# Packed 26-row Gram blocks in place of 32-row quadrants: transposed-input layout, stationary operand, block evacuation and its semaphore counts

A Trainium2 kernel in raw Bass, reviewed for correctness before it was run.

## The reference

~~~python
import numpy as np
import jax
import jax.numpy as jnp
def _softmax(x, axis=-1):
    return jax.nn.softmax(x, axis=axis)
def _gelu(x):
    return jax.nn.gelu(x, approximate=True)
def _silu(x):
    return jax.nn.silu(x)
def _sigmoid(x):
    return jax.nn.sigmoid(x)
def _layernorm(x, axis=-1, eps=1e-05):
    m = jnp.mean(x, axis=axis, keepdims=True)
    v = jnp.var(x, axis=axis, keepdims=True)
    return (x - m) / jnp.sqrt(v + eps)
def _scatter_add(tgt, idx, src, axis=0):
    return tgt.at[idx].add(src)
def _segment_sum(src, seg, n):
    return jax.ops.segment_sum(src, seg, n)
kernel_name = 'mk_rec_standalone_d1_rec_r8_b642ab'
def setup_inputs(seed: int=0):
    np.random.seed(seed)
    _w = jnp.asarray
    def _rec_inputs():
        import jax
        import jax.numpy as jnp
        _rk = jax.random.key(seed)
        r_embeddings = 8.78143e-05 + 1.00007 * jax.random.normal(jax.random.fold_in(_rk, 1), (2048, 27, 128), jnp.float32)
        return r_embeddings
    r_embeddings = _rec_inputs()
    def _L0_rec_setup():
        import jax, jax.numpy as jnp
        import numpy as np
        NUM_FEATURES = 27
        FEATURE_DIM = 128
        BATCH = 2048
        _TRIU_I, _TRIU_J = np.triu_indices(NUM_FEATURES, k=1)
        key = jax.random.key(seed)
        embeddings = jax.random.normal(key, (BATCH, NUM_FEATURES, FEATURE_DIM), dtype=jnp.float32)
        return {'embeddings': embeddings}
    _L0_rec_all = _L0_rec_setup()
    _L0_rec_in = {k: v for k, v in _L0_rec_all.items() if k in ()}
    del _L0_rec_all
    return {'r_embeddings': r_embeddings}
def reference(r_embeddings):
    import jax
    import jax.numpy as jnp
    def _L0_rec_ref(embeddings):
        import jax, jax.numpy as jnp
        import numpy as np
        NUM_FEATURES = 27
        FEATURE_DIM = 128
        BATCH = 2048
        _TRIU_I, _TRIU_J = np.triu_indices(NUM_FEATURES, k=1)
        B = embeddings.shape[0]
        interactions = jnp.einsum('bfd,bgd->bfg', embeddings, embeddings)
        flat_interactions = interactions[:, _TRIU_I, _TRIU_J]
        flat_embeddings = embeddings.reshape(B, -1)
        return jnp.concatenate([flat_embeddings, flat_interactions], axis=1)
    y = _L0_rec_ref(r_embeddings)
    return y
_drawn_inputs = setup_inputs
def setup_inputs(seed=0):
    import zlib
    import numpy as np
    out = dict(_drawn_inputs(seed))
    spreads = {}
    factors = {}
    for name, (base, spread) in spreads.items():
        noise = np.random.default_rng([zlib.crc32(name.encode()), seed]).standard_normal(out[name].shape)
        drawn = base * np.exp(spread * noise) if base else spread * noise
        out[name] = jnp.asarray(drawn.astype(out[name].dtype))
    for name, factor in factors.items():
        out[name] = (out[name] * factor).astype(out[name].dtype)
    return out
~~~

## The kernel before

This version passed the check below.

~~~python
from contextlib import ExitStack
import concourse.bass as bass
from concourse import mybir
F32 = mybir.dt.float32
ALU = mybir.AluOpType
P = 128
QUAD = 32
GROUP = P // QUAD
TILES_PER_SUPER = 4
BANK = 512
def build(nc, x, out):
    batches, feats, dim = x.shape
    assert dim == P and feats <= QUAD and batches % (P * TILES_PER_SUPER) == 0
    flat = feats * dim
    n_pairs = feats * (feats - 1) // 2
    firsts = feats - 1
    used = P - QUAD + firsts
    supers = batches // (P * TILES_PER_SUPER)
    assert supers >= 2
    groups = P // GROUP
    units = 4
    gram_unit = groups // units
    assert gram_unit * P == 2 * BANK
    tr_cut = [(feats * u + units - 1) // units for u in range(units + 1)]
    turn_cut = [(firsts * u + units - 1) // units for u in range(units + 1)]
    pair_at = [f * firsts - f * (f - 1) // 2 for f in range(feats)]
    fills = TILES_PER_SUPER * units + units
    with ExitStack() as ctx:
        def sb(name, shape):
            return ctx.enter_context(nc.sbuf_tensor(name, shape, F32))
        def sem(name):
            return ctx.enter_context(nc.semaphore(name))
        ident = sb("ident", [P, P])
        tile_x = [sb(f"tile_x{s}", [P, feats, dim]) for s in range(TILES_PER_SUPER)]
        xT = [sb(f"xT{s}", [P, P, QUAD]) for s in range(2)]
        gram = sb("gram", [P, TILES_PER_SUPER * groups, firsts])
        pairs = sb("pairs", [P, GROUP, n_pairs])
        tr_ps = [ctx.enter_context(nc.psum_tensor(f"tr_ps{s}", [P, 2, BANK // P, P], F32)) for s in range(2)]
        gram_ps = [ctx.enter_context(nc.psum_tensor(f"gram_ps{s}", [P, gram_unit, P], F32)) for s in range(2)]
        ident_zero = sem("ident_zero")
        consts_ready = sem("consts_ready")
        first_chunk = [sem(f"first_chunk{u}") for u in range(units)]
        x_loaded = [sem(f"x_loaded{s}") for s in range(TILES_PER_SUPER)]
        x_stored = [sem(f"x_stored{s}") for s in range(TILES_PER_SUPER)]
        tr_filled = sem("tr_filled")
        tr_copied = [sem(f"tr_copied{s}") for s in range(2)]
        gram_filled = sem("gram_filled")
        gram_copied = [sem(f"gram_copied{s}") for s in range(2)]
        pairs_stored = sem("pairs_stored")
        last_pairs_stored = sem("last_pairs_stored")
        pairs_free = sem("pairs_free")
        def rows(ap, tile):
            return ap[bass.ds(tile * P, P)]
        def halves(u):
            f0, f1 = tr_cut[u], tr_cut[u + 1]
            mid = f0 + (f1 - f0) // 2
            return (f0, mid), (mid, f1)
        def tr_fill(i, pos):
            return pos % 2, fills // 2 * i + pos // 2
        def turn_pos(final):
            return TILES_PER_SUPER * units if final else fills + 1
        def wait_pairs(eng, i, final):
            for u in (units - 2, units - 1):
                slot, uses = tr_fill(i, turn_pos(final) + u)
                eng.wait_ge(tr_copied[slot], 2 * (uses + 1))
        def pair_rows(i):
            dst = out[bass.ds(i * (P * TILES_PER_SUPER), P * TILES_PER_SUPER)]
            return dst.rearrange("(t b) n -> t b n", b=GROUP)[:, :, flat:flat + n_pairs]
        block = ctx.enter_context(nc.Block())
        @block.sync
        def _(sp):
            def load(tile, slot):
                sp.dma_start(tile_x[slot][:], rows(x, tile)).then_inc(x_loaded[slot], 16)
            def store(tile, slot):
                dst = rows(out, tile)[:, 0:flat].rearrange("p (f d) -> p f d", f=feats)
                sp.dma_start(dst, tile_x[slot][:]).then_inc(x_stored[slot], 16)
            for u in range(units):
                f0, f1 = tr_cut[u], tr_cut[u + 1]
                sp.dma_start(tile_x[0][:, f0:f1, :], x[0:P, f0:f1, :]).then_inc(first_chunk[u], 16)
            for s in range(1, TILES_PER_SUPER):
                load(s, s)
            for u in range(units):
                sp.wait_ge(first_chunk[u], 16)
            store(0, 0)
            with sp.Fori(0, supers - 1) as i:
                for m in range(1, TILES_PER_SUPER + 1):
                    slot, before = m % TILES_PER_SUPER, m - 1
                    sp.wait_ge(x_loaded[slot], 16 * i + 16)
                    store(4 * i + m, slot)
                    sp.wait_ge(tr_filled, fills * i + 4 * before + 4)
                    sp.wait_ge(x_stored[before], 16 * i + 16)
                    load(4 * i + m + 3, before)
            for m in range(1, TILES_PER_SUPER):
                sp.wait_ge(x_loaded[m], 16 * supers)
                store(4 * (supers - 1) + m, m)
            wait_pairs(sp, supers - 1, True)
            sp.dma_start(pair_rows(supers - 1), pairs[:]).then_inc(last_pairs_stored, 16)
            sp.wait_ge(last_pairs_stored, 16)
            for s in range(TILES_PER_SUPER):
                sp.wait_ge(x_stored[s], 16 * supers)
        @block.gpsimd
        def _(pool):
            nc.gpsimd.memset(ident[:], 0.0).then_inc(ident_zero, 1)
            pool.wait_ge(ident_zero, 1)
            nc.gpsimd.affine_select(out=ident[:], in_=ident[:], compare_op=ALU.not_equal, fill=1.0, base=0,
                                    pattern=[[-1, P]], channel_multiplier=1).then_inc(consts_ready, 1)
            for s in range(2):
                nc.gpsimd.memset(xT[s][:, :, feats:QUAD], 0.0).then_inc(consts_ready, 1)
            pool.sem_inc(pairs_free, 1)
            with pool.Fori(0, supers - 1) as i:
                wait_pairs(pool, i, False)
                pool.dma_start(pair_rows(i), pairs[:]).then_inc(pairs_stored, 16)
                pool.wait_ge(pairs_stored, 16 * i + 16)
                pool.sem_inc(pairs_free, 1)
        @block.tensor
        def _(pe):
            def transpose_unit(i, m, u):
                slot, uses = tr_fill(i, 4 * m + u)
                s = m % TILES_PER_SUPER
                pe.wait_ge(tr_copied[slot], 2 * uses)
                for half, (f0, f1) in enumerate(halves(u)):
                    for f in range(f0, f1):
                        last = nc.tensor.transpose(tr_ps[slot][:, half, f - f0, :], tile_x[s][:, f, :], ident[:])
                last.then_inc(tr_filled, 1)
            def gram_products(i, m, u):
                slot = u % 2
                pe.wait_ge(gram_copied[slot], 2 * (2 * (4 * i + m) + u // 2))
                src = xT[m % 2]
                for q in range(gram_unit):
                    b0 = (u * gram_unit + q) * GROUP
                    four = src[:, b0:b0 + GROUP, :]
                    last = nc.tensor.matmul(gram_ps[slot][0:used, q, 0:GROUP * firsts],
                                            four.rearrange("p b f -> p (b f)")[:, 1:1 + used],
                                            four[:, :, 0:firsts],
                                            start=True, stop=True)
                last.then_inc(gram_filled, 1)
            def wait_xT(i, m):
                for u in (units - 2, units - 1):
                    slot, uses = tr_fill(i, 4 * m + u)
                    pe.wait_ge(tr_copied[slot], 2 * (uses + 1))
            def turn_unit(i, u, final):
                slot, uses = tr_fill(i, turn_pos(final) + u)
                pe.wait_ge(tr_copied[slot], 2 * uses)
                for f in range(turn_cut[u], turn_cut[u + 1]):
                    n = f - turn_cut[u]
                    last = nc.tensor.transpose(tr_ps[slot][:, n // 4, n % 4, 0:used], gram[0:used, :, f],
                                               ident[0:used, 0:used])
                last.then_inc(tr_filled, 1)
            def supertile(i, final):
                for m in range(TILES_PER_SUPER):
                    for u in range(units):
                        if (m, u) >= (0, 2):
                            if u == 0:
                                wait_xT(i, m)
                            gram_products(i, m, u)
                        if (m, u) < (0, 1):
                            continue
                        ahead, v = m + 1 + (u + 1) // units, (u + 1) % units
                        if final and ahead >= TILES_PER_SUPER:
                            continue
                        if v == 0:
                            s = ahead % TILES_PER_SUPER
                            arrived = 16 * (ahead // TILES_PER_SUPER) + (0 if s == 0 else 16)
                            pe.wait_ge(x_loaded[s], 16 * i + arrived)
                        transpose_unit(i, ahead, v)
                if not final:
                    wait_xT(i, TILES_PER_SUPER)
                    gram_products(i, TILES_PER_SUPER, 0)
                for slot in range(2):
                    pe.wait_ge(gram_copied[slot], 2 * (2 * TILES_PER_SUPER * (i + 1)))
                for u in range(units):
                    turn_unit(i, u, final)
                if not final:
                    transpose_unit(i + 1, 1, 1)
                    gram_products(i, TILES_PER_SUPER, 1)
            pe.wait_ge(consts_ready, 3)
            for u in range(units):
                pe.wait_ge(first_chunk[u], 16)
                transpose_unit(0, 0, u)
            wait_xT(0, 0)
            gram_products(0, 0, 0)
            gram_products(0, 0, 1)
            pe.wait_ge(x_loaded[1], 16)
            transpose_unit(0, 1, 0)
            transpose_unit(0, 1, 1)
            with pe.Fori(0, supers - 1) as i:
                supertile(i, False)
            supertile(supers - 1, True)
        def copy_program(eng, copy, me):
            quads = (2 * me, 2 * me + 1)
            def copy_transposes(i, m, u):
                slot, _ = tr_fill(i, 4 * m + u)
                if u == 0 and not (isinstance(i, int) and 4 * i + m < 2):
                    eng.wait_ge(gram_filled, 16 * i + 4 * m - 4)
                eng.wait_ge(tr_filled, fills * i + 4 * m + u + 1)
                f0, f1 = halves(u)[me]
                copy(xT[m % 2][:, :, f0:f1],
                     tr_ps[slot][:, me, 0:f1 - f0, :].rearrange("p f b -> p b f")).then_inc(tr_copied[slot], 1)
            def copy_blocks(i, m, u):
                slot = u % 2
                eng.wait_ge(gram_filled, 16 * i + 4 * m + u + 1)
                t0 = (m % TILES_PER_SUPER) * groups + u * gram_unit
                for b in quads:
                    part = slice(b * QUAD, min(b * QUAD + QUAD, used))
                    last = copy(gram[part, t0:t0 + gram_unit, :],
                                gram_ps[slot][part, :, b * firsts:(b + 1) * firsts])
                last.then_inc(gram_copied[slot], 1)
            def copy_turns(i, u, final):
                slot, _ = tr_fill(i, turn_pos(final) + u)
                if u == 0:
                    eng.wait_ge(pairs_free, i + 1)
                eng.wait_ge(tr_filled, fills * i + turn_pos(final) + u + 1)
                mine = [f for f in range(turn_cut[u], turn_cut[u + 1]) if (f - turn_cut[u]) // 4 == me]
                for f in mine:
                    n = f - turn_cut[u]
                    src = tr_ps[slot][:, n // 4, n % 4, :].rearrange("p (b g) -> p b g", b=GROUP)
                    last = copy(pairs[:, :, pair_at[f]:pair_at[f] + firsts - f], src[:, :, f:firsts])
                last.then_inc(tr_copied[slot], 1)
            return copy_transposes, copy_blocks, copy_turns
        def run_copies(eng, copy, me):
            copy_transposes, copy_blocks, copy_turns = copy_program(eng, copy, me)
            def supertile(i, final):
                for m in range(TILES_PER_SUPER):
                    for u in range(units):
                        if (m, u) >= (0, 2):
                            copy_blocks(i, m, u)
                        if (m, u) < (0, 1):
                            continue
                        ahead, v = m + 1 + (u + 1) // units, (u + 1) % units
                        if final and ahead >= TILES_PER_SUPER:
                            continue
                        copy_transposes(i, ahead, v)
                for u in range(units):
                    copy_turns(i, u, final)
                if not final:
                    copy_blocks(i, TILES_PER_SUPER, 0)
                    copy_transposes(i + 1, 1, 1)
                    copy_blocks(i, TILES_PER_SUPER, 1)
            for u in range(units):
                copy_transposes(0, 0, u)
            copy_blocks(0, 0, 0)
            copy_blocks(0, 0, 1)
            copy_transposes(0, 1, 0)
            copy_transposes(0, 1, 1)
            with eng.Fori(0, supers - 1) as i:
                supertile(i, False)
            supertile(supers - 1, True)
        @block.vector
        def _(dve):
            run_copies(dve, nc.vector.tensor_copy, 0)
        @block.scalar
        def _(act):
            run_copies(act, nc.scalar.copy, 1)
def kernel(r_embeddings):
    import numpy as np
    import concourse.bacc as bacc
    from concourse.bass_utils import run_bass_kernel_spmd
    x = np.ascontiguousarray(r_embeddings)
    batches, feats, dim = x.shape
    width = feats * dim + feats * (feats - 1) // 2
    nc = bacc.Bacc("TRN2", target_bir_lowering=False, num_devices=1)
    x_dram = nc.dram_tensor("in_x_dram", x.shape, mybir.dt.from_np(x.dtype), kind="ExternalInput").ap()
    out_dram = nc.dram_tensor("out_dram", (batches, width), F32, kind="ExternalOutput").ap()
    build(nc, x_dram, out_dram)
    result = run_bass_kernel_spmd(nc, [{"in_x_dram": x}], core_ids=[0])
    return result.results[0]["out_dram"]
~~~

## The change

The change removes the padding to 32 features, so that `xT` holds exactly 27 features per row and each matmul yields a dense 104 by 104 product of four batch rows. Each PSUM slot of Gram products is now evacuated by one engine: VectorE takes even units and ScalarE takes odd ones. The diagonal blocks no longer start on legal partitions, so each copy starts at partition 0 or 64. The blocks are copied from last to first, so that later copies replace the surplus rows. The pad memsets go away and the semaphore counts shrink to one increment per evacuation.

~~~diff
--- before.py
+++ after.py
@@ -3,19 +3,18 @@
 from concourse import mybir
 F32 = mybir.dt.float32
 ALU = mybir.AluOpType
 P = 128
-QUAD = 32
-GROUP = P // QUAD
+GROUP = 4
 TILES_PER_SUPER = 4
 BANK = 512
 def build(nc, x, out):
     batches, feats, dim = x.shape
-    assert dim == P and feats <= QUAD and batches % (P * TILES_PER_SUPER) == 0
+    assert dim == P and GROUP * (feats - 1) <= P and batches % (P * TILES_PER_SUPER) == 0
     flat = feats * dim
     n_pairs = feats * (feats - 1) // 2
     firsts = feats - 1
-    used = P - QUAD + firsts
+    used = GROUP * firsts
     supers = batches // (P * TILES_PER_SUPER)
     assert supers >= 2
     groups = P // GROUP
     units = 4
@@ -31,10 +30,10 @@
         def sem(name):
             return ctx.enter_context(nc.semaphore(name))
         ident = sb("ident", [P, P])
         tile_x = [sb(f"tile_x{s}", [P, feats, dim]) for s in range(TILES_PER_SUPER)]
-        xT = [sb(f"xT{s}", [P, P, QUAD]) for s in range(2)]
-        gram = sb("gram", [P, TILES_PER_SUPER * groups, firsts])
+        xT = [sb(f"xT{s}", [P, P, feats]) for s in range(2)]
+        gram = sb("gram", [used, TILES_PER_SUPER * groups, firsts])
         pairs = sb("pairs", [P, GROUP, n_pairs])
         tr_ps = [ctx.enter_context(nc.psum_tensor(f"tr_ps{s}", [P, 2, BANK // P, P], F32)) for s in range(2)]
         gram_ps = [ctx.enter_context(nc.psum_tensor(f"gram_ps{s}", [P, gram_unit, P], F32)) for s in range(2)]
         ident_zero = sem("ident_zero")
@@ -103,10 +102,8 @@
             nc.gpsimd.memset(ident[:], 0.0).then_inc(ident_zero, 1)
             pool.wait_ge(ident_zero, 1)
             nc.gpsimd.affine_select(out=ident[:], in_=ident[:], compare_op=ALU.not_equal, fill=1.0, base=0,
                                     pattern=[[-1, P]], channel_multiplier=1).then_inc(consts_ready, 1)
-            for s in range(2):
-                nc.gpsimd.memset(xT[s][:, :, feats:QUAD], 0.0).then_inc(consts_ready, 1)
             pool.sem_inc(pairs_free, 1)
             with pool.Fori(0, supers - 1) as i:
                 wait_pairs(pool, i, False)
                 pool.dma_start(pair_rows(i), pairs[:]).then_inc(pairs_stored, 16)
@@ -123,17 +120,15 @@
                         last = nc.tensor.transpose(tr_ps[slot][:, half, f - f0, :], tile_x[s][:, f, :], ident[:])
                 last.then_inc(tr_filled, 1)
             def gram_products(i, m, u):
                 slot = u % 2
-                pe.wait_ge(gram_copied[slot], 2 * (2 * (4 * i + m) + u // 2))
+                pe.wait_ge(gram_copied[slot], 2 * (4 * i + m) + u // 2)
                 src = xT[m % 2]
                 for q in range(gram_unit):
                     b0 = (u * gram_unit + q) * GROUP
                     four = src[:, b0:b0 + GROUP, :]
-                    last = nc.tensor.matmul(gram_ps[slot][0:used, q, 0:GROUP * firsts],
-                                            four.rearrange("p b f -> p (b f)")[:, 1:1 + used],
-                                            four[:, :, 0:firsts],
-                                            start=True, stop=True)
+                    last = nc.tensor.matmul(gram_ps[slot][0:used, q, 0:used], four[:, :, 1:feats],
+                                            four[:, :, 0:firsts], start=True, stop=True)
                 last.then_inc(gram_filled, 1)
             def wait_xT(i, m):
                 for u in (units - 2, units - 1):
                     slot, uses = tr_fill(i, 4 * m + u)
@@ -166,15 +161,15 @@
                 if not final:
                     wait_xT(i, TILES_PER_SUPER)
                     gram_products(i, TILES_PER_SUPER, 0)
                 for slot in range(2):
-                    pe.wait_ge(gram_copied[slot], 2 * (2 * TILES_PER_SUPER * (i + 1)))
+                    pe.wait_ge(gram_copied[slot], 2 * TILES_PER_SUPER * (i + 1))
                 for u in range(units):
                     turn_unit(i, u, final)
                 if not final:
                     transpose_unit(i + 1, 1, 1)
                     gram_products(i, TILES_PER_SUPER, 1)
-            pe.wait_ge(consts_ready, 3)
+            pe.wait_ge(consts_ready, 1)
             for u in range(units):
                 pe.wait_ge(first_chunk[u], 16)
                 transpose_unit(0, 0, u)
             wait_xT(0, 0)
@@ -186,9 +181,10 @@
             with pe.Fori(0, supers - 1) as i:
                 supertile(i, False)
             supertile(supers - 1, True)
         def copy_program(eng, copy, me):
-            quads = (2 * me, 2 * me + 1)
+            block_rows = [(b, P // 2 if b * firsts >= P // 2 else 0, (b + 1) * firsts)
+                          for b in reversed(range(GROUP))]
             def copy_transposes(i, m, u):
                 slot, _ = tr_fill(i, 4 * m + u)
                 if u == 0 and not (isinstance(i, int) and 4 * i + m < 2):
                     eng.wait_ge(gram_filled, 16 * i + 4 * m - 4)
@@ -197,14 +193,15 @@
                 copy(xT[m % 2][:, :, f0:f1],
                      tr_ps[slot][:, me, 0:f1 - f0, :].rearrange("p f b -> p b f")).then_inc(tr_copied[slot], 1)
             def copy_blocks(i, m, u):
                 slot = u % 2
+                if slot != me:
+                    return
                 eng.wait_ge(gram_filled, 16 * i + 4 * m + u + 1)
                 t0 = (m % TILES_PER_SUPER) * groups + u * gram_unit
-                for b in quads:
-                    part = slice(b * QUAD, min(b * QUAD + QUAD, used))
-                    last = copy(gram[part, t0:t0 + gram_unit, :],
-                                gram_ps[slot][part, :, b * firsts:(b + 1) * firsts])
+                for b, p0, p1 in block_rows:
+                    last = copy(gram[p0:p1, t0:t0 + gram_unit, :],
+                                gram_ps[slot][p0:p1, :, b * firsts:(b + 1) * firsts])
                 last.then_inc(gram_copied[slot], 1)
             def copy_turns(i, u, final):
                 slot, _ = tr_fill(i, turn_pos(final) + u)
                 if u == 0:
@@ -212,9 +209,9 @@
                 eng.wait_ge(tr_filled, fills * i + turn_pos(final) + u + 1)
                 mine = [f for f in range(turn_cut[u], turn_cut[u + 1]) if (f - turn_cut[u]) // 4 == me]
                 for f in mine:
                     n = f - turn_cut[u]
-                    src = tr_ps[slot][:, n // 4, n % 4, :].rearrange("p (b g) -> p b g", b=GROUP)
+                    src = tr_ps[slot][:, n // 4, n % 4, 0:used].rearrange("p (b g) -> p b g", b=GROUP)
                     last = copy(pairs[:, :, pair_at[f]:pair_at[f] + firsts - f], src[:, :, f:firsts])
                 last.then_inc(tr_copied[slot], 1)
             return copy_transposes, copy_blocks, copy_turns
         def run_copies(eng, copy, me):
~~~

## The check

The check is the build for the chip, then a run in the instruction-level simulator with its race detector on. The run must end, and the outputs must be finite and agree with the reference within bounds. The ways it can end:

A. it passes
B. a data race: two accesses to the same memory (SBUF, PSUM or DRAM) that nothing orders, a PSUM bank conflict among them
C. a semaphore race: a wait that different increments can meet, or an increment or clear that is not ordered with a wait and can change what the wait sees
D. deadlock or hang: instructions wait on each other for ever, whether the build finds the cycle, the simulator stops, or the run times out
E. NaN or inf turns up in an output or on the way
F. wrong values: finite, but they differ from the reference by more than the check allows
G. a read of memory that was never written or still holds another tile's data, or an access out of bounds
H. the build refuses the kernel: no space, an operand or instruction that the hardware rules do not allow, or a check of the builder such as low-precision accumulation
I. the chip stops the program with an error

## The review, before the run

Numbers used: `feats`=27, `firsts`=26, `used`=104, `supers`=4, `gram_unit`=8, `fills`=20.

**`gram`, writes within one evacuation (least trusted).** `block_rows` evaluates to (3, 64, 104), (2, 0, 78), (1, 0, 52), (0, 0, 26). All four copies write `gram[p0:p1, t0:t0 + gram_unit, :]` with the same `t0` and all 26 columns.
- The copy for b=2 rewrites rows 64–77, which b=3 has just written with off-diagonal values.
- The copy for b=1 rewrites rows 0–51 of b=2, and b=0 rewrites rows 0–25 of b=1.
- The result is right only if the writes land in program order. In that order rows 78–103 come from b=3, 52–77 from b=2, 26–51 from b=1 and 0–25 from b=0.

Nothing but queue order stands between these writes. Only `last.then_inc(gram_copied[slot], 1)` signals, and the engine does not wait on itself between copies. The old code wrote disjoint quadrants, so it never had this overlap.

Elsewhere the kernel does not lean on queue order for a dependency within one engine: `pool.wait_ge(ident_zero, 1)` separates the memset from the `affine_select`. The Trainium skill's "VectorE: DVE Perf Modes" says that the drain between Vector instructions does not make a same-engine read-after-write safe. It does not settle write-after-write. Strict FIFO makes the stored values plausible, but a detector that asks for a completed wait would report the pair.

**`gram`, across engines.** VectorE and ScalarE write different `t0` ranges. PE reads only after `gram_copied[slot]` reaches `2 * TILES_PER_SUPER * (i + 1)`. Each slot gets 2 copies per tile over 4 tiles, which is 8 per supertile, so the count matches. Both engines pass all four `tr_filled` waits in `copy_turns` before they write the next supertile's blocks. Safe.

**`gram_ps`.** Before use n of a slot, PE waits for `2 * (4 * i + m) + u // 2` = n increments, and exactly one engine supplies one per use. Each slot spans its own two banks and has a single reader, so readers no longer share a bank. The matmul writes all of `[0:used, q, 0:used]`, so the surplus rows that are read were written. Safe.

**Lost waits.** The early `return` drops a `gram_filled` wait on the other engine. Reuse of `xT` still has its own `eng.wait_ge(gram_filled, 16 * i + 4 * m - 4)`, which covers every product of tile m−2. Safe.

**`tr_ps`, `pairs`, `tile_x`.** The counts are unchanged. Turn positions 21–24 run on to position 25, which is `transpose_unit(i + 1, 1, 1)`. `pairs_free` reaches 1+3=4, as the final supertile needs. Safe.

**Progress.** The copy engines follow PE's order, and each PE wait refers to an earlier copy. The product for `(i, 4, 0)` issued ahead of the turns waits for 8(i+1), which is reached before the turns. No cycle found.

**Constants and initialisation.** `consts_ready` now has one increment and one wait for 1. The halves of the four units cover all 27 features, so `xT` needs no memset.

**Operands.** Partition ranges start at 0 or 64, with 40 rows from 64. The stationary operand `four[:, :, 1:feats]` now has two free dimensions (4 by 26, steps 27 and 1). The moving operand already had that form, but a builder check on the stationary side is a small risk. The packed PSUM tensors fill the eight banks as before, and SBUF use shrinks.

**Indices and numerics.** Row b·26+g holds feature g+1. `src[:, :, f:firsts]` then picks pairs (f, g+1) with g ≥ f, which fits `pair_at`. The arithmetic stays fp32.

Only the overlapping copies remain without a line that orders them.

A 0.37, B 0.48, C 0.01, D 0.02, E 0.01, F 0.03, G 0.01, H 0.06, I 0.01

Forecast: B

## The result

The version was refused by the build.

~~~text
AssertionError: matmul: the stationary operand (lhsT) lowers to [[3456, 128], [27, 4], [1, 26]], which must be a [K, M] pattern with exactly one free dimension (got 3 dims including the partition dim); slice or rearrange lhsT so its free dims merge (the compiler back end: "RHS AP can only have one free dimension")
  line 261, in kernel: build(nc, x_dram, out_dram)
  line 112, in build: @block.tensor
  line 176, in _: gram_products(0, 0, 0)
  line 129, in gram_products: last = nc.tensor.matmul(gram_ps[slot][0:used, q, 0:used], four[:, :, 1:feats],
~~~

## The repair

A later version passed the same check. Against the failing version:

~~~diff
--- before.py
+++ after.py
@@ -9,11 +9,12 @@
 BANK = 512
 def build(nc, x, out):
     batches, feats, dim = x.shape
-    assert dim == P and GROUP * (feats - 1) <= P and batches % (P * TILES_PER_SUPER) == 0
+    assert dim == P and GROUP * feats <= P and batches % (P * TILES_PER_SUPER) == 0
     flat = feats * dim
     n_pairs = feats * (feats - 1) // 2
     firsts = feats - 1
-    used = GROUP * firsts
+    cols = GROUP * firsts
+    used = GROUP * feats - 1
     supers = batches // (P * TILES_PER_SUPER)
     assert supers >= 2
     groups = P // GROUP
@@ -45,6 +46,7 @@
         tr_copied = [sem(f"tr_copied{s}") for s in range(2)]
         gram_filled = sem("gram_filled")
         gram_copied = [sem(f"gram_copied{s}") for s in range(2)]
+        block_copied = [sem(f"block_copied{n}") for n in range(2)]
         pairs_stored = sem("pairs_stored")
         last_pairs_stored = sem("last_pairs_stored")
         pairs_free = sem("pairs_free")
@@ -126,7 +128,8 @@
                 for q in range(gram_unit):
                     b0 = (u * gram_unit + q) * GROUP
                     four = src[:, b0:b0 + GROUP, :]
-                    last = nc.tensor.matmul(gram_ps[slot][0:used, q, 0:used], four[:, :, 1:feats],
+                    rows_of_four = four.rearrange("p b f -> p (b f)")[:, 1:GROUP * feats]
+                    last = nc.tensor.matmul(gram_ps[slot][0:used, q, 0:cols], rows_of_four,
                                             four[:, :, 0:firsts], start=True, stop=True)
                 last.then_inc(gram_filled, 1)
             def wait_xT(i, m):
@@ -182,7 +185,7 @@
                 supertile(i, False)
             supertile(supers - 1, True)
         def copy_program(eng, copy, me):
-            block_rows = [(b, P // 2 if b * firsts >= P // 2 else 0, (b + 1) * firsts)
+            block_rows = [(b, P // 2 if b * feats >= P // 2 else 0, b * feats + firsts)
                           for b in reversed(range(GROUP))]
             def copy_transposes(i, m, u):
                 slot, _ = tr_fill(i, 4 * m + u)
@@ -198,10 +201,13 @@
                     return
                 eng.wait_ge(gram_filled, 16 * i + 4 * m + u + 1)
                 t0 = (m % TILES_PER_SUPER) * groups + u * gram_unit
-                for b, p0, p1 in block_rows:
-                    last = copy(gram[p0:p1, t0:t0 + gram_unit, :],
-                                gram_ps[slot][p0:p1, :, b * firsts:(b + 1) * firsts])
-                last.then_inc(gram_copied[slot], 1)
+                before = (GROUP - 1) * (2 * (4 * i + m) + u // 2)
+                for n, (b, p0, p1) in enumerate(block_rows):
+                    if n:
+                        eng.wait_ge(block_copied[me], before + n)
+                    copy(gram[p0:p1, t0:t0 + gram_unit, :],
+                         gram_ps[slot][p0:p1, :, b * firsts:(b + 1) * firsts]
+                         ).then_inc(block_copied[me] if n < GROUP - 1 else gram_copied[slot], 1)
             def copy_turns(i, u, final):
                 slot, _ = tr_fill(i, turn_pos(final) + u)
                 if u == 0:
@@ -210,7 +216,7 @@
                 mine = [f for f in range(turn_cut[u], turn_cut[u + 1]) if (f - turn_cut[u]) // 4 == me]
                 for f in mine:
                     n = f - turn_cut[u]
-                    src = tr_ps[slot][:, n // 4, n % 4, 0:used].rearrange("p (b g) -> p b g", b=GROUP)
+                    src = tr_ps[slot][:, n // 4, n % 4, 0:GROUP * feats].rearrange("p (b g) -> p b g", b=GROUP)
                     last = copy(pairs[:, :, pair_at[f]:pair_at[f] + firsts - f], src[:, :, f:firsts])
                 last.then_inc(tr_copied[slot], 1)
             return copy_transposes, copy_blocks, copy_turns
~~~

## Which parts matter

Each of these was run through the same check:

- the repair without its part at lines 12 to 12 (from `assert dim == P and GROUP * (feats - 1) <= P and batches % (P * TILES_`) of the failing version: passed the check
- only the part of the repair at lines 16 to 16 (from `used = GROUP * firsts`) of the failing version: was refused by the build ("AssertionError: matmul output partition dimension mismatch: expected 104 (lhsT free dimension), but got 107 /   line 262, in kernel: build(nc, x_dram, out_dram) /   line 113, in build: @block.tensor")
- the repair without its part at lines 129 to 129 (from `last = nc.tensor.matmul(gram_ps[slot][0:used, q, 0:used], four[:, :, 1`) of the failing version: was refused by the build ("AssertionError: matmul output partition dimension mismatch: expected 104 (lhsT free dimension), but got 107 /   line 266, in kernel: build(nc, x_dram, out_dram) /   line 114, in build: @block.tensor")
- the repair without its part at lines 185 to 185 (from `block_rows = [(b, P // 2 if b * firsts >= P // 2 else 0, (b + 1) * fir`) of the failing version: produced NaN or inf ("NonfiniteError: tr_ps1 has 384 nan elements, 3.4090909090909087%")
- the repair without its part at lines 201 to 213 (from `for b, p0, p1 in block_rows:`) of the failing version: was refused by the build ("ValueError: Cannot solve for g in group ["b", "g"]. input_dims = [["p"], ["b", "g"]], input_shape = [128, 107], assignments = {"b": 4} /   line 250, in _: run_copies(dve, nc.vector.tensor_copy, 0) /   line 246, in run_copies: supertile(i, False)")
- only the part of the repair at lines 12 to 12 (from `assert dim == P and GROUP * (feats - 1) <= P and batches % (P * TILES_`) of the failing version: was refused by the build, as before

## Why

**The fault.** The failing line is the stationary operand of the Gram matmul:

`last = nc.tensor.matmul(gram_ps[slot][0:used, q, 0:used], four[:, :, 1:feats],`

After the change `xT` has the shape `[P, P, feats]` with `feats` = 27, so one partition row holds 128 × 27 = 3456 elements. `four` takes 4 batch rows of 27 features. Slicing `1:feats` keeps 26 of every 27, so the pattern is 4 steps of 27 with 26 steps of 1 inside. With an inner step of 1, these two dims merge only when the outer step equals the length of the inner run, and 27 is not 26. The result is the message's `[[3456, 128], [27, 4], [1, 26]]`, which has two free dims where `matmul` accepts exactly one for `lhsT`. The first call, `gram_products(0, 0, 0)`, stops the build, and nothing is simulated.

The version before had the same hole between rows (26 of 32 used), but merged first and sliced second: `four.rearrange("p b f -> p (b f)")[:, 1:1 + used]`. That gave one run of 122 columns, surplus columns included. The moving operand `four[:, :, 0:firsts]` has two free dims in the old version and in the repair, and both build. The limit therefore falls on the stationary side only.

**What removes it.** The repair returns to merging first: `rows_of_four = four.rearrange("p b f -> p (b f)")[:, 1:GROUP * feats]`. Steps 27 and 1 over 4 × 27 merge to 108 elements, and the slice leaves one free dim of 107. This cures the fault, because the operand now has the required form. The price is three surplus rows (26, 53, 80), each holding feature 0 of the next batch row.

Three further parts follow from the 107 rows:
- `used = GROUP * feats - 1` and `cols` size the output. With this part alone the build finds 104 against 107. With the repair minus the new operand, it finds the same mismatch.
- `block_rows` moves from a pitch of 26 to 27. Without it the last row copied is 103, so rows 104–106 of `gram` are never written while the turn transposes read 107 rows. Three columns over 128 partitions make the 384 NaN elements reported. The first turn unit is at position 21, which is slot 1, hence `tr_ps1`. The percentage fits ScalarE's read for f = 4, which covers 4 × 22 columns: 3 of 88 is 3.409%.
- The turn source becomes `0:GROUP * feats`, since 107 does not divide by 4. Column 107 and the surplus columns are dropped by `src[:, :, f:firsts]`.

The new `assert` on `GROUP * feats` has no effect at this size: the repair without it passed.

**Not settled.** The `block_copied` semaphores order the overlapping copies into `gram`. They play no part in this refusal. They were removed only together with the turn-source line, and that run stopped at `Cannot solve for g`. Whether the overlap would be reported as a race without them is not run.

## On a chip

The build refuses the kernel, so this version never yields a program for a chip. The tool message gives the limit as the compiler back end's own ("RHS AP can only have one free dimension"); no run here shows what the hardware would do with such an operand.

## The review in hindsight

The review worked out the exact pattern and then let it go: "The moving operand already had that form, but a builder check on the stationary side is a small risk." It assumed that a form accepted for one matmul operand is nearly certain to be accepted for the other, and gave H 0.06.

The removed line gave a reason to check that. The old code flattened and sliced only the stationary operand, `four.rearrange("p b f -> p (b f)")[:, 1:1 + used]`, and left the moving operand as `four[:, :, 0:firsts]`. It paid for it too: 122 output rows where 104 were useful. The 32-row pitch also put each block on a legal start partition, so the line hints at a rule on the stationary side without proving one, and the change deleted exactly that form.

The forecast of B rested on the overlapping `gram` copies. The description of the overlap is right, and the repair does order those copies. The build stopped before any simulation and no run isolates that part, so the race is neither confirmed nor refuted.

## What to carry to other kernels

When a change rewrites an operand of a plain matmul (DoubleRow has its own 3D form), write out its step and count pairs and check that the stationary operand's free dims merge into one. A contiguous slice that keeps several but not all elements of each inner row prevents the merge; flattening first and slicing afterwards keeps one run, at the cost of surplus rows. A form accepted for the moving operand says nothing about the stationary one. If surplus rows come in, carry the new row pitch through the output extent, the evacuation ranges and every later split, since leaving out the evacuation ranges failed here, and so did leaving out the later split together with the copy ordering; the repair without the new output extent was not run.
